# A change to a kernel

A Trainium2 kernel in Tile. Each change is traced through the code before it is run; then its result is given, and at the end why.

## The inputs

The reference program's inputs, by name, type and shape:

~~~text
x: float32 [128, 128, 128, 1]
L0_tok_w1: float32 [8, 8, 1, 64]
L0_tok_g1: float32 [64]
L0_tok_b1: float32 [64]
L0_tok_m1: float32 [64]
L0_tok_v1: float32 [64]
L0_tok_w2: float32 [4, 4, 64, 256]
L0_tok_g2: float32 [256]
L0_tok_b2: float32 [256]
L0_tok_m2: float32 [256]
L0_tok_v2: float32 [256]
L0_attn_Wq: float32 [256, 256]
L0_attn_Wk: float32 [256, 256]
L0_attn_Wv: float32 [256, 256]
L0_attn_w_mlp: float32 [32]
L0_attn_b_mlp: float32 [1]
L0_ffn_norm_w: float32 [256]
L0_ffn_router_w: float32 [4, 256]
L0_ffn_router_b: float32 [4]
L0_ffn_qkv_w: float32 [4, 192, 64]
L0_ffn_proj_w: float32 [4, 64, 64]
L0_ffn_proj_b: float32 [4, 64]
L0_ffn_out_w: float32 [256, 256]
L1_attn_Wq: float32 [256, 256]
L1_attn_bq: float32 [256]
L1_attn_Wk: float32 [256, 256]
L1_attn_bk: float32 [256]
L1_attn_Wv: float32 [256, 256]
L1_attn_bv: float32 [256]
L1_ffn_gate_w: float32 [256, 8]
L1_ffn_gate_b: float32 [8]
L1_ffn_w1: float32 [8, 256, 1024]
L1_ffn_b1: float32 [8, 1024]
L1_ffn_w2: float32 [8, 1024, 256]
L1_ffn_b2: float32 [8, 256]
~~~

## The kernel

This version passes the check below. Parts that the changes do not touch are left out, as marked.

~~~python
from contextlib import ExitStack
import numpy as np
import concourse.bass as bass
import concourse.tile as tile
from concourse import mybir
from concourse.bass_types import dram_disjoint_views
from concourse.masks import make_identity
from concourse._compat import with_exitstack
F32 = mybir.dt.float32
I32 = mybir.dt.int32
AF = mybir.ActivationFunctionType
ALU = mybir.AluOpType
AX = mybir.AxisListType
PSUM = bass.MemoryType.PSUM
DRAM = bass.MemoryType.DRAM
P = 128
B = 128
T = 64
D = 256
LN_EPS = 1e-5
BN_EPS = 1e-3
E, CAP, F = 8, 1280, 1024
# ... lines 23 to 29 left out
        self.ident = const.tile([P, P], F32, name="ident")
        make_identity(nc, self.ident)
        self.nhalf = const.tile([P, T], F32, name="nhalf")
# ... lines 33 to 39 left out
def bcast(ap, axis, n):
    v = ap.unsqueeze(axis)
    shape = list(v.shape)
    shape[axis] = n
    return v.to_broadcast(shape)
def tokenizer(c, x, w1, bn1, w2, bn2):
    tc, nc, h2 = c.tc, c.nc, c.h2
    N = B // 2
    with (
# ... lines 49 to 54 left out
        tc.tile_pool(name="tp2", bufs=3, space=PSUM) as ps2,
    ):
        rows = {}
        def load(r, eng=nc.sync):
            rows[r] = xt = xp.tile([P, 8, B], F32, tag="xt", name="xt")
            eng.dma_start(xt, x[r])
# ... lines 61 to 96 left out
                pa = ps1.tile([P, 4, B], F32, tag="pa", name="pa")
# ... lines 98 to 211 left out
def relu_attention(c, wqkv, wmlp, bmlp):
    tc, nc, h2 = c.tc, c.nc, c.h2
    NB = 16
    NP = NB // 2
    with (
        tc.tile_pool(name="aw", bufs=1) as wp,
        tc.tile_pool(name="an", bufs=2) as np_,
        tc.tile_pool(name="ab", bufs=2) as bp,
        tc.tile_pool(name="aat", bufs=1) as atp,
        tc.tile_pool(name="amv", bufs=3) as mvp,
        tc.tile_pool(name="amg", bufs=5) as mgp,
        tc.tile_pool(name="ama", bufs=3) as map_,
        tc.tile_pool(name="ae", bufs=2) as ep,
        tc.tile_pool(name="aps", bufs=2, space=PSUM) as pss,
        tc.tile_pool(name="apc", bufs=2, space=PSUM) as psc,
        tc.tile_pool(name="apq", bufs=3, space=PSUM) as psq,
        tc.tile_pool(name="apt", bufs=1, space=PSUM) as pst,
    ):
# ... lines 230 to 250 left out
                    self.mv = np_.tile([P, NP, 2], F32, tag="mv", name="mv")
# ... lines 252 to 256 left out
                    self.rs = np_.tile([P, NP], F32, tag="rs", name="rs")
# ... lines 258 to 277 left out
            def transpose(self, i):
                if i == 0:
                    self.xT = bp.tile([P, 2, NP, P], F32, tag="xT", name="xT")
                self.ps["x", i] = pt = psq.tile([P, 2, 2, P], F32, tag="pq", name="pt")
                for fc in range(2):
                    for n in range(2):
                        nc.tensor.transpose(
                            pt[:, fc, n], self.xn[:, 2 * i + n, fc * P : fc * P + P], c.ident
                        )
            def transposed(self, i, vector=False):
                copy = nc.vector.tensor_copy if vector else nc.scalar.copy
                copy(self.xT[:, :, 2 * i : 2 * i + 2], self.ps.pop(("x", i)))
# ... lines 290 to 304 left out
            def values(self, i):
                self.ps["v", i] = pv = psq.tile([P, 2, D], F32, tag="pq", name="pv")
                for j in range(2):
                    for fi in range(2):
                        nc.tensor.matmul(
                            pv[:, j],
                            self.xT[:, fi, 2 * i + j],
                            w[:, fi, 2 * D : 3 * D],
                            start=(fi == 0),
                            stop=(fi == 1),
                        )
# ... lines 316 to 375 left out
            def added(self, i):
                hv = h2[:, self.p0 + 2 * i : self.p0 + 2 * i + 2].rearrange("p n (d g) -> p n d g", g=8)
                pt = self.ps.pop(("h", i))
                nc.vector.tensor_add(hv, hv, pt.rearrange("p n (g d) -> p n d g", d=32))
        class Chunk:
# ... lines 381 to 385 left out
            def begin(self):
                self.sc = pss.tile([P, 8, T], F32, tag="sc", name="sc")
                nc.tensor.matmul(self.sc, c.ident, bcast(self.blk.kb, 1, 8), start=True, stop=False)
# ... lines 389 to 432 left out
            def transpose(self):
                self.pt = pt = pst.tile([P, 8, 64], F32, tag="pt", name="pt")
                rows = c.ident.rearrange("p (a b r) -> p b a r", b=2, r=32)
                for j in range(8):
                    for par in range(2):
                        nc.tensor.matmul(
                            pt[par * 64 : par * 64 + 64, j], self.e[:, j], rows[:, par], start=True, stop=True
                        )
            def transposed(self):
                blk, q0 = self.blk, self.q0
                if q0 == 0:
                    blk.at = atp.tile([P, 64, T], F32, tag="at", name="at")
                nc.scalar.copy(blk.at[:, :, q0 : q0 + 8], self.pt.rearrange("p q c -> p c q"))
        blocks = [Block(b0) for b0 in range(0, B, NB)]
        work = {}
        def at(n, place, *steps):
            work.setdefault((n, place), []).extend(steps)
# ... lines 450 to 608 left out
def expert_attention(c, hd, normw, wr, br, wqkv, wvT, wproj, bproj, wout):
    tc, nc, h2 = c.tc, c.nc, c.h2
    SCALE = float(1.0 / np.sqrt(np.float32(32)))
    NP = B // 2
    NB = 4
    with (
        tc.tile_pool(name="fw", bufs=1) as wp,
        tc.tile_pool(name="fb", bufs=3) as bp,
        tc.tile_pool(name="fn", bufs=2) as np_,
        tc.tile_pool(name="fv", bufs=3) as vp,
        tc.tile_pool(name="fe", bufs=4) as ep,
        tc.tile_pool(name="fps", bufs=2, space=PSUM) as pss,
        tc.tile_pool(name="fpq", bufs=4, space=PSUM) as psq,
    ):
# ... lines 623 to 633 left out
        wv = wp.tile([32, 8, 64], F32, name="wv")
# ... lines 635 to 641 left out
        one = wp.tile([P, NB], F32, name="one")
# ... lines 643 to 657 left out
        pb = psq.tile([4, D], F32, tag="pq", name="pb")
        for fc in range(2):
# ... lines 660 to 669 left out
        class Block:
            def __init__(self, p0):
                self.p0, self.gT = p0, gTs[p0 // NB % 3]
            def statistics(self, n0):
                if n0 == 0:
                    self.mv = np_.tile([P, NB, 2], F32, tag="mv", name="mv")
# ... lines 676 to 679 left out
            def factors(self):
                self.rs = rs = np_.tile([P, NB], F32, tag="rs", name="rs")
                self.ra = ra = np_.tile([P, NB], F32, tag="ra", name="ra")
                self.mr = mr = np_.tile([P, NB], F32, tag="mr", name="mr")
                mean, var = self.mv[:, :, 0], self.mv[:, :, 1]
# ... lines 685 to 702 left out
            def transpose(self, fc):
                self.pt = psq.tile([P, NB, P], F32, tag="pq", name="ptx")
                for n in range(NB):
                    nc.tensor.transpose(self.pt[:, n], self.xn[:, n, fc * P : fc * P + P], c.ident)
            def transposed(self, fc):
                if fc == 0:
                    self.xT = bp.tile([P, 2, NB, P], F32, tag="xT", name="xT")
                nc.scalar.activation(self.xT[:, fc], self.pt, AF.Copy, scale=nw[:, fc : fc + 1])
            def logits(self):
                self.pg = pg = psq.tile([P, NB, 4], F32, tag="pq", name="pg")
# ... lines 713 to 728 left out
            def gates(self):
                nc.gpsimd.tensor_mul(self.gate, self.gate, bcast(self.gm, 2, 4))
# ... lines 731 to 733 left out
            def gates_transposed(self):
                nc.scalar.copy(self.gT[0 : 4 * NB, :], self.pgt)
        class Pair:
            def __init__(self, p, blk):
# ... lines 738 to 740 left out
                self.qk = vp.tile([P, 4, 2, 2, P], F32, tag="qk", name="qk", bufs=2)
                self.v = vp.tile([P, 4, 2, D], F32, tag="v", name="v")
            def queries_keys(self, fc):
# ... lines 744 to 754 left out
            def values(self, fc):
# ... lines 756 to 767 left out
                for par in range(2):
                    copy = nc.scalar.copy if fc == 0 else nc.vector.tensor_copy
                    copy(self.v[:, 2 * fc + par], pv[par])
            def scores(self):
# ... lines 772 to 801 left out
            def transposed(self, x):
                e = self.e.pop(x)
                self.pT[x] = pT = ep.tile([P, 2, 4, P], F32, tag="pT", name="pT")
                for h in range(2):
                    pt = psq.tile([P, 4, P], F32, tag="pq", name="pt")
                    for cq in range(4):
                        i = h * 8 + cq * 2
                        nc.tensor.transpose(
                            pt[:, cq, :], e[:, i : i + 2, :].rearrange("p e s -> p (e s)"), c.ident
                        )
                    nc.scalar.copy(pT[:, h], pt)
            def mixed(self):
# ... lines 814 to 828 left out
            def output(self):
                p = self.p
                po = psq.tile([P, D], F32, tag="pq", name="po")
# ... lines 832 to 842 left out
        def at(n, place, f, *a):
            key = (n, place) if n >= 0 else "first"
            work.setdefault(key, []).append(lambda: f(*a))
# ... lines 846 to 867 left out
        with tc.manual_schedule():
# ... lines 869 to 872 left out
            for p in range(NP):
# ... lines 874 to 896 left out
                if old:
                    old.mixed()
                if new:
                    new.values(0)
                    new.values(1)
                if old:
                    old.output()
                do((p, "PE"))
                old, cur = cur, new
            for x in range(2):
                old.transposed(x)
            old.mixed()
# ... lines 909 to 916 stand in the diff
        tc.tile_pool(name="lg", bufs=2) as gp,
        tc.tile_pool(name="lh", bufs=1) as hp,
        tc.tile_pool(name="lpp", bufs=3, space=PSUM) as psp,
        tc.tile_pool(name="lpt", bufs=2, space=PSUM) as pst,
        tc.tile_pool(name="lps", bufs=1, space=PSUM) as pss,
        tc.tile_pool(name="lpo", bufs=2, space=PSUM) as pso,
    ):
        w = wp.tile([P, 2, 2 * D], F32, name="w")
        nc.scalar.dma_start(w, wqk.rearrange("(c p) n -> p c n", p=P))
        wvs = wp.tile([P, 2, D], F32, name="wvs")
        nc.scalar.dma_start(wvs, wv.rearrange("(c p) n -> p c n", p=P))
        bs = wp.tile([P, 2 * D], F32, name="bs")
# ... lines 929 to 941 stand in the diff
            nc.gpsimd.memset(share[hh * 64 : hh * 64 + 64, hh * 64 : hh * 64 + 64], 1.0 / 64)
        class Group:
            def __init__(self, g):
                self.g = g
            def load(self):
                g = self.g
                self.x = gp.tile([P, NG, D], F32, tag="x", name="x", bufs=4)
# ... lines 949 to 966 stand in the diff
                )
            def transpose(self):
                self.xT = xT = gp.tile([P, 2, NG, B], F32, tag="xT", name="xT", bufs=5)
                for fc in range(2):
                    pt = pst.tile([P, NG, B], F32, tag="pt", name="pt")
                    for j in range(NG):
                        nc.tensor.transpose(pt[:, j, :], self.x[:, j, fc * P : fc * P + P], c.ident)
                    nc.scalar.copy(xT[:, fc], pt)
        class Heads:
            def __init__(self, n, groups):
                self.n, self.groups = n, groups
            def begin(self):
# ... lines 979 to 985 stand in the diff
            def queries_keys(self, i):
                self.pq = pq = psp.tile([P, 2 * D], F32, tag="pp", name="pq")
                for fc in range(2):
                    nc.tensor.matmul(pq, self.features(i, fc), w[:, fc], start=(fc == 0), stop=(fc == 1))
            def queries_keys_kept(self, i):
                o = self.qk.rearrange("p s d (t g) -> p (s d) t g", g=8)[:, :, i, :]
                nc.vector.tensor_add(
                    o, self.pq.rearrange("p (d g) -> p d g", g=8), bs.rearrange("p (d g) -> p d g", g=8)
                )
            def values(self, j):
                if j == 0:
                    self.v = hp.tile([P, 32, P], F32, tag="v", name="v")
# ... lines 998 to 1003 left out
                nc.scalar.copy(
                    self.v[:, :, j * 16 : j * 16 + 16].rearrange("p d (t g) -> p d t g", g=8),
                    pv.rearrange("p t (d g) -> p d t g", g=8),
                )
            def values_transposed(self, k):
                if k == 0:
                    self.vT = hp.tile([P, 32, B], F32, tag="vT", name="vT")
# ... lines 1011 to 1019 stand in the diff
                    nc.vector.tensor_max(self.m, self.q[:, 0:8], self.q[:, 8:16])
                elif n < 3:
                    nc.vector.tensor_max(self.m, self.m, self.q[:, 8 * n + 8 : 8 * n + 16])
# ... lines 1023 to 1028 stand in the diff
                self.mc = hp.tile([P, 1], F32, tag="mc", name="mc")
                self.dg = hp.tile([P, P], F32, tag="dg", name="dg")
                nc.vector.tensor_reduce(self.mc, pm, AX.X, ALU.max)
                nc.vector.tensor_scalar_mul(self.dg, c.ident, self.mc)
            def spread(self):
                self.pb = pss.tile([P, P], F32, tag="ps", name="pb")
                nc.tensor.matmul(self.pb, ones, self.dg, start=True, stop=True)
            def q_less(self, n):
                x = self.q[:, 8 * n : 8 * n + 8]
                nc.vector.tensor_sub(x, x, bcast(self.pb, 1, 8))
            def q_exp(self, n):
                x = self.q[:, 16 * n : 16 * n + 16]
                nc.scalar.activation(x, x, AF.Exp)
            def k_max(self, hh):
                if hh == 0:
                    self.ks = hp.tile([P, 2, 32], F32, tag="ks", name="ks")
                nc.vector.tensor_reduce(self.ks[:, hh], self.k[:, :, hh * 64 : hh * 64 + 64], AX.X, ALU.max)
            def k_less(self, hh, n):
                x = self.k[:, 16 * n : 16 * n + 16, hh * 64 : hh * 64 + 64]
                nc.gpsimd.tensor_sub(x, x, bcast(self.ks[:, hh, 16 * n : 16 * n + 16], 2, 64))
            def k_exp(self, hh):
                x = self.k[:, :, hh * 64 : hh * 64 + 64]
                nc.scalar.activation(x, x, AF.Exp)
            def k_sum(self, hh):
# ... lines 1053 to 1065 stand in the diff
                        )
            def scores_kept(self):
                self.am = hp.tile([P, 64], F32, tag="am", name="am")
                nc.vector.tensor_copy(self.am, self.pa)
            def scores_sums(self):
                pr = pss.tile([P, 64], F32, tag="ps", name="pr")
                nc.tensor.matmul(pr, share, self.am, start=True, stop=True)
                rq = hp.tile([P, 64], F32, tag="rq", name="rq")
                nc.vector.reciprocal(rq, pr)
                nc.vector.tensor_mul(self.am, self.am, rq)
            def mixed(self, k):
                pool, tag = (psp, "pp") if self.n == 3 and k % 2 else (pso, "po")
                self.po = [pool.tile([P, 8, 64], F32, tag=tag, name="po") for hh in range(2)]
                for d in range(8):
                    for hh in range(2):
                        r = slice(hh * 64, hh * 64 + 64)
                        nc.tensor.matmul(
                            self.po[hh][:, d, :], self.vT[r, 8 * k + d, :], self.am[r, :], start=True, stop=True
                        )
            def added(self, k):
                for hh in range(2):
                    f = hh * 32 + 8 * k
                    o = self.h[:, :, f : f + 8]
                    nc.vector.tensor_add(o, o, self.po[hh].rearrange("p d n -> p n d"))
            def written(self):
                for y in (hx, out):
                    nc.sync.dma_start(y[:, :, self.n * 64 : self.n * 64 + 64], self.h)
# ... lines 1093 to 1164 stand in the diff
                y.statistics(i)
                if i == 3:
                    y.factors()
            if g + 1 < 16:
                y = groups[g + 1]
                y.normal(i)
                if i == 3:
                    y.transpose()
            if i == 3 and g + 5 < 16:
                groups[g + 5].load()
        with tc.manual_schedule():
            for g in range(4):
                groups[g].load()
            for g in range(3):
                for i in range(NG):
                    groups[g].statistics(i)
                groups[g].factors()
                if g == 0:
                    for i in range(NG):
# ... lines 1184 to 1217 stand in the diff
        self.wsum = gp.tile([P, E], F32, name="wsum")
        with c.tc.tile_pool(name="gw", bufs=1, space=PSUM) as gpp:
            pw = gpp.tile([P, E], F32, name="pw")
            for fc in range(2):
                nc.tensor.matmul(pw, self.ones, wgs[:, fc, :], start=(fc == 0), stop=(fc == 1))
            nc.vector.tensor_copy(self.wsum, pw)
        def steps(name, pattern, shape, base=0, rows=0):
            t = gp.tile(shape, F32, name=name)
# ... lines 1226 to 1229 left out
        self.ten = steps("ten", [[-1, E]], [P, E], base=E)
# ... lines 1231 to 1234 left out
        self.before = gp.tile([P, P], F32, name="before")
# ... lines 1236 to 1239 left out
        self.one = gp.tile([P, T], F32, name="one")
# ... lines 1241 to 1251 left out
def route(c, k, gfd):
    tc, nc = c.tc, c.nc
    with (
        tc.tile_pool(name="mg", bufs=1) as gp,
        tc.tile_pool(name="mn", bufs=2) as np_,
        tc.tile_pool(name="mgp", bufs=1, space=PSUM) as gpp,
    ):
        def g8(name):
            return gp.tile([P, T, E], F32, name=name)
        def g1(name):
            return gp.tile([P, T], F32, name=name)
        pb, oh, cs, dev, sq = g8("pb"), g8("oh"), g8("cs"), g8("dev"), g8("sq")
        mean, rs, var, m, gf, pos = (g1(n) for n in ("mean", "rs", "var", "m", "gf", "pos"))
        parts = k.sth.rearrange("p t n (s k) -> p t (n s) k", k=3)
        nc.vector.tensor_reduce(mean, parts[:, :, :, 1], AX.X, ALU.add)
        nc.vector.tensor_scalar_mul(mean, mean, 1.0 / 8)
        nc.vector.tensor_sub(dev, parts[:, :, :, 1], bcast(mean, 2, 8))
        nc.vector.tensor_mul(sq, dev, dev)
        nc.vector.tensor_reduce(m, sq, AX.X, ALU.add)
        nc.vector.tensor_reduce(var, parts[:, :, :, 2], AX.X, ALU.add)
        nc.vector.tensor_scalar(m, m, 1.0 / 8, LN_EPS, ALU.mult, ALU.add)
# ... lines 1273 to 1288 stand in the diff
        nc.vector.tensor_sub(pb, pb, bcast(m, 2, E))
        nc.scalar.activation(sq, pb, AF.Exp)
        nc.vector.scalar_tensor_tensor(oh, pb, 0.0, bcast(k.ten, 1, T), ALU.is_ge, ALU.mult)
        nc.vector.tensor_reduce(m, oh, AX.X, ALU.max)
        nc.vector.tensor_tensor(oh, bcast(k.ten, 1, T), bcast(m, 2, E), ALU.is_equal)
        for e in range(E):
            nc.vector.tensor_tensor_scan(cs[:, :, e], k.one, oh[:, :, e], 0.0, ALU.mult, ALU.add)
        pp = gpp.tile([P, 2, E], F32, name="pp")
        nc.tensor.matmul(pp[:, 0], k.before, cs[:, T - 1, :], start=True, stop=True)
        nc.tensor.matmul(pp[:, 1], k.ones, cs[:, T - 1, :], start=True, stop=True)
        nc.vector.tensor_reduce(gf, sq, AX.X, ALU.add)
# ... lines 1300 to 1302 left out
        full = gp.tile([P, NF, E], F32, name="full")
        nblk, end, first = (gp.tile([P, E], F32, name=n) for n in ("nblk", "end", "first"))
        past = gp.tile([P, NBLK, E], F32, name="past")
        be = gp.tile([P, NBLK + 1], F32, name="be")
        nc.vector.tensor_tensor(full, bcast(pp[:, 1], 1, NF), bcast(k.step, 2, E), ALU.is_gt)
        nc.vector.tensor_reduce(nblk, full.rearrange("p n e -> p e n"), AX.X, ALU.add)
        nc.vector.tensor_tensor_scan(end, k.one[:, 0:E], nblk, 0.0, ALU.mult, ALU.add)
# ... lines 1310 to 1316 left out
        row = gp.tile([P, 3, T], I32, name="row")
        at = gp.tile([P, 2, T], F32, name="at")
# ... lines 1319 to 1323 left out
        NQ = 8
        for t0 in range(0, T, T // NQ):
            ts = slice(t0, t0 + T // NQ)
# ... lines 1327 to 1351 left out
def experts(c, hx, gfd, out, w1, w2, b2):
# ... lines 1353 to 1357 left out
    with (
        tc.tile_pool(name="ew", bufs=1) as wp,
        tc.tile_pool(name="ex", bufs=2) as xp,
        tc.tile_pool(name="ept", bufs=2, space=PSUM) as pst,
        tc.tile_pool(name="eph", bufs=3, space=PSUM) as psh,
        tc.tile_pool(name="epo", bufs=3, space=PSUM) as pso,
        ExitStack() as nest,
    ):
        def ring(n, shape, name):
            return [wp.tile(shape, F32, name=f"{name}{i}") for i in range(n)]
# ... lines 1368 to 1375 left out
        class Block:
# ... lines 1377 to 1381 left out
            def load(self):
# ... lines 1383 to 1407 left out
            def moments(self):
                st = xp.tile([P, 2, 6], F32, tag="st", name="st")
                for r in range(2):
                    nc.vector.bn_stats(st[:, r, :], self.g[:, r, :])
                for r in range(2):
                    nc.vector.bn_aggr(self.mv[:, r, :], st[:, r, :])
                rs = self.mv[:, :, 1]
                nc.gpsimd.tensor_scalar_add(rs, rs, LN_EPS)
                nc.gpsimd.tensor_tensor(rs, rs, c.nhalf[:, 0:2], ALU.pow)
# ... lines 1417 to 1426 left out
            def transpose(self):
                pt = pst.tile([P, 2, 2, P], F32, tag="pt", name="pt")
                for r in range(2):
                    for fc in range(2):
                        nc.tensor.transpose(
                            pt[:, fc, r, :], self.xn[:, r, fc * P : fc * P + P], c.ident
                        )
                nc.vector.tensor_copy(self.xt, pt.rearrange("p c r n -> p c (r n)"))
            def hidden(self):
                self.hT = xp.tile([P, 8, BLK], F32, tag="hT", name="hT")
                for f in range(0, 8, 2):
# ... lines 1438 to 1444 left out
                    for j in range(2):
                        nc.scalar.activation(
# ... lines 1447 to 1449 left out
                            bias=self.w1[:, 2 * F + f + j : 2 * F + f + j + 1],
                        )
            def outcome(self):
                y = xp.tile([P, 2, D], F32, tag="y", name="y")
                for r in range(2):
                    po = pso.tile([P, D], F32, tag="po", name="po")
# ... lines 1456 to 1510 left out
def vit_tower(ctx: ExitStack, tc: tile.TileContext, a, out):
    const = ctx.enter_context(tc.tile_pool(name="const", bufs=1))
    dram = ctx.enter_context(tc.tile_pool(name="dram", bufs=1, space=DRAM))
    c = Ctx(tc, const)
    hd = dram.tile([B, T, D], F32, name="hd")
    hx = dram.tile([B, T, D], F32, name="hx")
    gfd = dram.tile([B * T, 1], F32, name="gfd")
    with tc.tile_pool(name="stream", bufs=1) as sp:
        c.h2 = sp.tile([P, B // 2, D], F32, name="h2")
        tokenizer(c, a["x"], a["w1"], a["bn1"], a["w2"], a["bn2"])
        relu_attention(c, a["wqkv0"], a["wmlp"], a["bmlp"])
        expert_attention(
            c, hd, a["normw"], a["wr"], a["br"], a["wqkvf"], a["wvf"], a["wproj"], a["bproj"], a["wout"]
        )
# ... lines 1525 to 1531 stand in the diff
    o = {}
    x = i["x"].reshape(B // 2, 2, 16, 8, 8, 2, 8)
    x = x.transpose(2, 5, 3, 6, 4, 1, 0).reshape(16, 2, 64, 8, B)
    ev, od = x[:, :, :, 0::2], x[:, :, :, 1::2]
    x = [np.concatenate(y, axis=2) for y in ((ev[:, 0], od[:, 0]), (od[:, 1], ev[:, 1]))]
    o["x"] = np.concatenate(x, axis=1)
    o["w1"] = i["L0_tok_w1"].reshape(64, 64)
    o["bn1"] = np.stack([i[f"L0_tok_{k}1"] for k in "gbmv"], axis=1)
    w2 = i["L0_tok_w2"].reshape(4, 4, 64, 8, 2, 8, 2).transpose(0, 1, 2, 4, 6, 3, 5).reshape(4, 4, 64, D)
    o["w2"] = np.stack([w2[:, 1::-1], w2[:, 3:1:-1]]).reshape(2, 4, P, D)
    bn2 = np.stack([i[f"L0_tok_{k}2"] for k in "gbmv"], axis=0)
    o["bn2"] = bn2.reshape(4, 8, 2, 8, 2).transpose(1, 3, 0, 2, 4).reshape(64, 4, 4)
    q, k, v = (i[f"L0_attn_W{n}"].T for n in "qkv")
    v = v.reshape(D, 32, 8).transpose(0, 2, 1).reshape(D, D)
    o["wqkv0"] = np.concatenate([q, k, v], axis=1)
    o["wmlp"] = i["L0_attn_w_mlp"].reshape(32, 1)
    o["bmlp"] = i["L0_attn_b_mlp"]
    o["normw"] = i["L0_ffn_norm_w"].reshape(2, P).T
    o["wr"] = i["L0_ffn_router_w"].T
    o["br"] = i["L0_ffn_router_b"]
    w = i["L0_ffn_qkv_w"].reshape(4, 3, 64, 64)
    o["wqkvf"] = w[:, :2].transpose(3, 1, 0, 2).reshape(64, 512)
    o["wvf"] = w[:, 2].reshape(8, 32, 64).transpose(1, 0, 2)
    o["wproj"] = i["L0_ffn_proj_w"].reshape(4, 64, 2, 32).transpose(3, 0, 2, 1).reshape(32, 8, 64)
    o["bproj"] = i["L0_ffn_proj_b"].T
    o["wout"] = i["L0_ffn_out_w"].T
    q, k, v = (i[f"L1_attn_W{n}"].T.reshape(D, 8, 32).transpose(0, 2, 1).reshape(D, D) for n in "qkv")
    o["wqk1"], o["wv1"] = np.concatenate([q, k], axis=1), v
# ... lines 1560 to 1565 stand in the diff
    o["we2"] = i["L1_ffn_w2"].reshape(8, 8, P, D).transpose(0, 2, 1, 3).reshape(8, P, 8 * D)
    o["be2"] = i["L1_ffn_b2"]
    return {k: np.ascontiguousarray(v) for k, v in o.items()}
def kernel(**inputs):
    import concourse.bacc as bacc
    from concourse.bass_utils import run_bass_kernel_spmd
    nc = bacc.Bacc("TRN2", target_bir_lowering=False, num_devices=1)
# ... lines 1573 to 1577 left out
    out = nc.dram_tensor("out", (B, T, D), F32, kind="ExternalOutput").ap()
# ... lines 1579 to 1582 left out
~~~

## The check

Each version is built for the chip and then run in the instruction-level simulator with its race detector on. The run must end, and the outputs must be finite and agree with the reference within bounds. A version can fail by a data race, a semaphore race, a deadlock, NaN or inf, wrong values, a read of memory that it has not written, or a refusal by the build. The simulator fills memory that was never written with NaN and refuses most reads of bytes that still belong to an earlier tile. Tile gives a tile its slot at its first write; tiles of one tag take their slots in the order in which the code first writes them, while other ready work may be reordered; a deadlock over slots is found when the kernel is built.

## Change 1, to the kernel above

~~~diff
--- before.py
+++ after.py
@@ -909,8 +909,9 @@
             do((NP, "ACT"))
             old.output()
         assert not work
-def linear_attention(c, hd, hx, out, lgs, sth, wqk, bqk, wv, bv, wgb):
+def linear_attention(c, hd, hx, out, k, wqk, bqk, wv, bv, wvT, bvT, wgd):
     tc, nc = c.tc, c.nc
+    lgs, sth = k.lgs, k.sth
     NG = 4
     with (
         tc.tile_pool(name="lw", bufs=1) as wp,
@@ -929,13 +930,28 @@
         nc.scalar.dma_start(bs, bqk.partition_broadcast(P))
         bvs = wp.tile([P, 32], F32, name="bvs")
         nc.scalar.dma_start(bvs, bv)
-        wgs = wp.tile([P, 4, 32], F32, name="wgs")
-        nc.gpsimd.memset(wgs, 0.0)
-        for j in range(2):
-            r = slice(j * 64, j * 64 + 64)
-            nc.scalar.dma_start(wgs[r, :, j * E : j * E + E], wgb.rearrange("(p f) e -> f p e", f=64))
-        ones = wp.tile([P, P], F32, name="ones")
-        nc.gpsimd.memset(ones, 1.0)
+        wm = wp.tile([P, 2, 8, 9, E], F32, name="wm")
+        ub = wp.tile([P, 4, E], F32, name="ub")
+        tmp = hp.tile([P, 32 * P], F32, tag="v", name="tmp")
+        nc.sync.dma_start(tmp[0:32, 0 : 8 * D], wvT)
+        nc.sync.dma_start(tmp[0:32, 8 * D : 8 * D + P], bvT)
+        nc.sync.dma_start(tmp[0:32, 9 * D : 9 * D + 64], wgd)
+        wgd = tmp[0:32, 9 * D : 9 * D + 64]
+        for fc in range(2):
+            pw = pst.tile([P, 8, 8, E], F32, tag="pt", name="pw")
+            for g in range(8):
+                o = g * D + fc * P
+                nc.tensor.matmul(pw[:, g].rearrange("p h e -> p (h e)"), tmp[0:32, o : o + P], wgd, start=True, stop=True)
+            nc.vector.tensor_copy(wm[:, fc, :, 0:8].rearrange("p h e g -> p g h e"), pw)
+            nc.vector.tensor_copy(wm[:, fc, :, 8], bcast(k.wgs[:, fc], 1, 8))
+        pw = pso.tile([P, 4, 2, E], F32, tag="po", name="pw")
+        nc.tensor.matmul(
+            pw.rearrange("p n h e -> p (n h e)"), tmp[0:32, 8 * D : 8 * D + P], wgd, start=True, stop=True
+        )
+        for hh in range(2):
+            r = slice(hh * 64, hh * 64 + 64)
+            nc.vector.tensor_copy(ub[r], pw[r, :, hh])
+        ones = k.ones
         share = wp.tile([P, P], F32, name="share")
         nc.gpsimd.memset(share, 0.0)
         for hh in range(2):
@@ -949,18 +965,20 @@
                 nc.sync.dma_start(self.x, hd[:, g * NG : g * NG + NG, :])
             def statistics(self, j):
                 if j == 0:
-                    self.mv = gp.tile([P, NG, 2], F32, tag="mv", name="mv", bufs=4)
+                    self.mv = k.mvs[:, self.g * NG : self.g * NG + NG, :]
                     self.rs = gp.tile([P, NG], F32, tag="rs", name="rs", bufs=4)
+                    self.sd = gp.tile([P, NG], F32, tag="sd", name="sd", bufs=8)
                     self.nb = gp.tile([P, NG], F32, tag="nb", name="nb", bufs=4)
                 st = gp.tile([P, 6], F32, tag="st", name="st")
                 nc.vector.bn_stats(st, self.x[:, j, :])
                 nc.vector.bn_aggr(self.mv[:, j, :], st)
             def factors(self):
                 mean, var = self.mv[:, :, 0], self.mv[:, :, 1]
-                nc.gpsimd.tensor_scalar_add(self.rs, var, LN_EPS)
-                nc.gpsimd.tensor_tensor(self.rs, self.rs, c.nhalf[:, 0:NG], ALU.pow)
+                nc.gpsimd.tensor_scalar_add(self.sd, var, LN_EPS)
+                nc.gpsimd.tensor_tensor(self.rs, self.sd, c.nhalf[:, 0:NG], ALU.pow)
                 nc.gpsimd.tensor_mul(self.nb, mean, self.rs)
                 nc.gpsimd.tensor_sub(self.nb, c.zero[:, 0:NG], self.nb)
+                nc.gpsimd.tensor_mul(self.sd, self.sd, self.rs)
             def normal(self, j):
                 nc.scalar.activation(
                     self.x[:, j], self.x[:, j], AF.Identity, bias=self.nb[:, j : j + 1], scale=self.rs[:, j : j + 1]
@@ -979,7 +997,11 @@
                 self.qk = hp.tile([P, 2, 32, P], F32, tag="qk", name="qk", bufs=2)
                 self.q, self.k = self.qk[:, 0], self.qk[:, 1]
             def load(self):
-                self.h = hp.tile([P, T, 64], F32, tag="h", name="h", bufs=2)
+                if self.n == 3:
+                    h = hp.tile([P, 2, 32, P], F32, tag="qk", name="h3", bufs=2)
+                    self.h = h[:, 0].rearrange("p d n -> p (d n)").rearrange("p (t f) -> p t f", f=64)
+                else:
+                    self.h = hp.tile([P, T, 64], F32, tag="h", name="h")
                 nc.sync.dma_start(self.h, hd[:, :, self.n * 64 : self.n * 64 + 64])
             def features(self, i, fc):
                 return self.groups[i // NG].xT[:, fc, i % NG, :]
@@ -1011,9 +1033,60 @@
                 pt = pst.tile([P, 4, B], F32, tag="pt", name="pt")
                 for j in range(4):
                     nc.tensor.transpose(pt[:, j, :], self.v[:, 4 * k + j, :], c.ident)
+                if self.n == 3 and k % 3 < 2:
+                    nc.vector.tensor_add(self.vT[:, 4 * k : 4 * k + 4], pt, bcast(bvs[:, 4 * k : 4 * k + 4], 2, B))
+                    return
                 for j in range(4):
                     d = 4 * k + j
                     nc.scalar.activation(self.vT[:, d, :], pt[:, j, :], AF.Identity, bias=bvs[:, d : d + 1])
+            def gates(self, q):
+                if q == 0:
+                    self.u = hp.tile([P, E, P], F32, tag="u", name="u", bufs=2)
+                g = self.groups[q]
+                pu = pso.tile([P, NG, 9, E], F32, tag="po", name="pu")
+                for j in range(NG):
+                    for fc in range(2):
+                        nc.tensor.matmul(
+                            pu[:, j].rearrange("p o e -> p (o e)"),
+                            g.xT[:, fc, j, :],
+                            wm[:, fc, 2 * self.n + q // 2].rearrange("p o e -> p (o e)"),
+                            start=(fc == 0),
+                            stop=(fc == 1),
+                        )
+                nc.scalar.copy(
+                    self.u.rearrange("p e (t g) -> p e t g", g=8)[:, :, q * NG : q * NG + NG],
+                    pu[:, :, 0:8].rearrange("p t e g -> p e t g"),
+                )
+                o = lgs[:, :, g.g * NG : g.g * NG + NG].rearrange("p e t -> p t e")
+                b = gp.tile([P, NG, E], F32, tag="b", name="b")
+                nc.vector.tensor_mul(b, pu[:, :, 8], bcast(g.sd, 2, E))
+                nc.vector.tensor_add(o, o, b)
+            def gates_transposed(self, k):
+                if k == 0:
+                    self.uT = hp.tile([P, E, B], F32, tag="uT", name="uT")
+                pt = pst.tile([P, 4, B], F32, tag="pt", name="pt")
+                for j in range(4):
+                    nc.tensor.transpose(pt[:, j, :], self.u[:, 4 * k + j, :], c.ident)
+                if self.n == 3:
+                    nc.vector.tensor_add(
+                        self.uT[:, 4 * k : 4 * k + 4], pt, bcast(ub[:, 3, 4 * k : 4 * k + 4], 2, B)
+                    )
+                    return
+                for j in range(4):
+                    e = 4 * k + j
+                    nc.scalar.activation(
+                        self.uT[:, e, :], pt[:, j, :], AF.Identity, bias=ub[:, self.n, e : e + 1]
+                    )
+            def gates_mixed(self):
+                self.pg = pss.tile([P, E, T], F32, tag="ps", name="pg")
+                for e in range(E):
+                    for hh in range(2):
+                        r = slice(hh * 64, hh * 64 + 64)
+                        nc.tensor.matmul(
+                            self.pg[:, e, :], self.uT[r, e, :], self.am[r, :], start=(hh == 0), stop=(hh == 1)
+                        )
+            def gates_added(self):
+                nc.vector.tensor_add(lgs, lgs, self.pg)
             def largest(self, n):
                 if n == 0:
                     self.m = hp.tile([P, 8, P], F32, tag="m", name="m")
@@ -1023,6 +1096,39 @@
                 else:
                     for s in (4, 2, 1):
                         nc.vector.tensor_max(self.m[:, 0:s], self.m[:, 0:s], self.m[:, s : 2 * s])
+            def largest_of(self, hh):
+                r = slice(hh * 64, hh * 64 + 64)
+                if hh == 0:
+                    self.m = hp.tile([P, 8, P], F32, tag="m", name="m")
+                m = self.m.rearrange("p s n -> p (s n)")[:, hh * 512 : hh * 512 + 512]
+                m = m.rearrange("p (s n) -> p s n", n=64)
+                self.mh = m
+                nc.vector.tensor_max(m, self.q[:, 0:8, r], self.q[:, 8:16, r])
+                for s in (16, 24):
+                    nc.vector.tensor_max(m, m, self.q[:, s : s + 8, r])
+                for s in (4, 2, 1):
+                    nc.vector.tensor_max(m[:, 0:s], m[:, 0:s], m[:, s : 2 * s])
+            def maximum_of(self, hh):
+                pool, tag = (pss, "ps") if hh else (pst, "pt")
+                pm = pool.tile([64, P], F32, tag=tag, name="pm")
+                nc.tensor.transpose(pm, self.mh[:, 0, :], c.ident)
+                self.mc = hp.tile([P, 1], F32, tag="mc", name="mc")
+                self.dg = hp.tile([P, P], F32, tag="dg", name="dg")
+                nc.vector.tensor_reduce(self.mc[0:64], pm, AX.X, ALU.max)
+                nc.vector.tensor_scalar_mul(self.dg[0:64, 0:64], c.ident[0:64, 0:64], self.mc[0:64])
+            def spread_of(self, hh):
+                pool, tag = (pss, "ps") if hh else (pst, "pt")
+                self.pb = pool.tile([P, 64], F32, tag=tag, name="pb")
+                nc.tensor.matmul(self.pb, ones[0:64], self.dg[0:64, 0:64], start=True, stop=True)
+            def q_less_of(self, hh, n):
+                x = self.q[:, 16 * n : 16 * n + 16, hh * 64 : hh * 64 + 64]
+                nc.vector.tensor_sub(x, x, bcast(self.pb, 1, 16))
+            def q_exp_of(self, hh, n):
+                x = self.q[:, 16 * n : 16 * n + 16, hh * 64 : hh * 64 + 64]
+                nc.scalar.activation(x, x, AF.Exp)
+            def k_exp_of(self, hh, n):
+                x = self.k[:, 16 * n : 16 * n + 16, hh * 64 : hh * 64 + 64]
+                nc.scalar.activation(x, x, AF.Exp)
             def maximum(self):
                 pm = pss.tile([P, P], F32, tag="ps", name="pm")
                 nc.tensor.transpose(pm, self.m[:, 0, :], c.ident)
@@ -1053,13 +1159,14 @@
                 nc.vector.tensor_reduce(self.ks[:, hh], self.k[:, :, hh * 64 : hh * 64 + 64], AX.X, ALU.add)
                 nc.vector.reciprocal(self.ks[:, hh], self.ks[:, hh])
             def k_over_sum(self, hh, n):
-                eng = nc.vector if self.n == 3 and hh == 1 else nc.gpsimd
+                eng = nc.vector if (hh, n) == (1, 0) else nc.gpsimd
                 x = self.k[:, 16 * n : 16 * n + 16, hh * 64 : hh * 64 + 64]
                 eng.tensor_mul(x, x, bcast(self.ks[:, hh, 16 * n : 16 * n + 16], 2, 64))
-            def scores(self):
-                self.pa = pss.tile([P, 64], F32, tag="ps", name="pa")
+            def scores(self, heads=(0, 1)):
+                if 0 in heads:
+                    self.pa = pss.tile([P, 64], F32, tag="ps", name="pa")
                 for d in range(32):
-                    for hh in range(2):
+                    for hh in heads:
                         r = slice(hh * 64, hh * 64 + 64)
                         nc.tensor.matmul(
                             self.pa[r, :], self.k[:, d, r], self.q[:, d, r], start=(d == 0), stop=(d == 31)
@@ -1093,72 +1200,113 @@
             def moments(self, n0, n):
                 for i in range(n0, n0 + n):
                     nc.vector.bn_stats(sth[:, i, self.n, :], self.h[:, i, :])
-            def transposed(self, k):
-                pt = pst.tile([P, 4, B], F32, tag="pt", name="pt")
-                for j in range(4):
-                    t = 8 * k + 2 * j
-                    nc.tensor.transpose(
-                        pt[:, j, :], self.h[:, t : t + 2, :].rearrange("p t f -> p (t f)"), c.ident
-                    )
-                hT = hp.tile([P, 4, B], F32, tag=f"hT{k % 4}", name="hT")
-                nc.scalar.copy(hT, pt)
-                if k % 4 == 0:
-                    self.hT = []
-                self.hT.append(hT)
-            def gates(self, x):
-                self.pg = pso.tile([P, 4, B], F32, tag="po", name="pg")
-                for s in range(4):
-                    nc.tensor.matmul(
-                        self.pg[s * 32 : s * 32 + 32].rearrange("p j b -> p (j b)"),
-                        wgs[:, self.n, :],
-                        self.hT[s].rearrange("p j b -> p (j b)"),
-                        start=True,
-                        stop=True,
-                    )
-            def gates_added(self, x):
-                if self.n == 0:
-                    nc.vector.tensor_copy(lgs[:, x], self.pg)
-                else:
-                    nc.vector.tensor_add(lgs[:, x], lgs[:, x], self.pg)
         groups = [Group(g) for g in range(16)]
         heads = [Heads(n, groups[4 * n : 4 * n + 4]) for n in range(4)]
         work = {}
         def at(n, i, f, *a):
             work.setdefault((n, i), []).append(lambda: f(*a))
-        for n, x in enumerate(heads):
+        for n, x in enumerate(heads[0:3]):
             m = n + 1
-            for i in range(3):
-                at(m, i // 2, x.largest, i)
-            at(m, 1, x.largest, 3)
-            at(m, 2, x.maximum)
-            at(m, 2, x.k_max, 0)
-            at(m, 3, x.spread)
-            at(m, 3, x.k_max, 1)
+            if n > 0:
+                y = heads[n - 1]
+                for i in range(4):
+                    at(n + i // 2, (15, 15, 0, 1)[i], y.moments, 16 * i, 16)
+            at(m, 3, x.load)
             for i in range(4):
-                at(m, 3 + i // 2, x.k_less, i // 2, i % 2)
-                at(m, 4 + i // 2, x.q_less, i)
+                at(m, 2 + i // 2, x.largest, i)
+            at(m, 4, x.maximum)
+            at(m, 4, x.k_max, 0)
+            at(m, 5, x.k_less, 0, 0)
+            at(m, 5, x.k_less, 0, 1)
+            at(m, 5, x.spread)
+            at(m, 5, x.k_max, 1)
+            at(m, 6, x.k_less, 1, 0)
+            at(m, 6, x.k_less, 1, 1)
+            for i in range(4):
+                at(m, (5, 6, 6, 7)[i], x.q_less, i)
             for hh in range(2):
-                at(m, 5 + hh, x.k_exp, hh)
-                at(m, 6 + hh, x.q_exp, hh)
-                at(m, 6 + hh, x.k_sum, hh)
-                at(m, 7 + hh, x.k_over_sum, hh, 0)
-                at(m, 7 + hh, x.k_over_sum, hh, 1)
-            for k, i in enumerate((0, 0, 1, 1, 2, 3, 4, 5)):
-                at(m, i + (4 if n == 3 else 0), x.values_transposed, k)
+                at(m, 6 + hh, x.k_exp, hh)
+                at(m, 7 + hh, x.q_exp, hh)
+                at(m, 7 + hh, x.k_sum, hh)
+                at(m, 8 + hh, x.k_over_sum, hh, 1)
+                at(m, 8 + hh, x.k_over_sum, hh, 0)
+            for i, t in enumerate((0, 0, 1, 1, 2, 3, 4, 5)):
+                at(m, t, x.values_transposed, i)
+            for i in range(2):
+                at(m, 8 + i, x.gates_transposed, i)
             at(m, 10, x.scores)
+            if m == 3:
+                at(m, 10, heads[3].k_max, 0)
             at(m, 10, x.scores_kept)
             at(m, 11, x.scores_sums)
-            for k in range(4):
-                at(m, 11 + k, x.mixed, k)
-                at(m, 12 + k, x.added, k)
+            for i in range(4):
+                at(m, 11 + i, x.mixed, i)
+                at(m, 12 + i, x.added, i)
+            at(m, 12, x.gates_mixed)
+            at(m, 13, x.gates_added)
             at(m, 15, x.written)
-            for k in range(8):
-                at(m + 1, 1 + k, x.transposed, k)
-            for k in range(4):
-                at(m + 1, 8 + k, x.moments, 16 * k, 16)
-            for k in range(2):
-                at(m + 1, 4 + 4 * k, x.gates, k)
-                at(m + 1, 5 + 4 * k, x.gates_added, k)
+        x = heads[3]
+        at(3, 9, x.largest_of, 0)
+        at(3, 11, x.load)
+        at(3, 11, x.maximum_of, 0)
+        at(3, 12, x.spread_of, 0)
+        for i in range(2):
+            at(3, 11, x.k_less, 0, i)
+            at(3, 12 + i, x.q_less_of, 0, i)
+            at(3, 13, x.k_exp_of, 0, i)
+            at(3, 14, x.q_exp_of, 0, i)
+            at(3, 15, x.k_over_sum, 0, i)
+        at(3, 14, x.k_sum, 0)
+        for n, x in enumerate(heads):
+            for q in range(4):
+                at(n, (1, 5, 9, 15)[q], x.gates, q)
+        def last():
+            x, y = heads[3], heads[2]
+            x.k_max(1)
+            x.values(0)
+            x.k_less(1, 0)
+            x.k_less(1, 1)
+            x.largest_of(1)
+            x.values(1)
+            x.values(2)
+            x.k_exp_of(1, 0)
+            x.maximum_of(1)
+            x.values(3)
+            x.k_exp_of(1, 1)
+            x.spread_of(1)
+            x.q_less_of(1, 0)
+            x.values(4)
+            x.q_exp_of(1, 0)
+            x.q_less_of(1, 1)
+            x.k_sum(1)
+            x.values(5)
+            x.q_exp_of(1, 1)
+            x.k_over_sum(1, 1)
+            x.k_over_sum(1, 0)
+            x.values(6)
+            y.moments(0, 16)
+            x.scores((0,))
+            x.values(7)
+            y.moments(16, 8)
+            x.scores((1,))
+            x.scores_kept()
+            x.gates_transposed(0)
+            x.scores_sums()
+            x.gates_transposed(1)
+            for k_ in range(8):
+                x.values_transposed(k_)
+            x.gates_mixed()
+            x.mixed(0)
+            x.gates_added()
+            y.moments(24, 8)
+            for k_ in range(4):
+                x.added(k_)
+                if k_ < 3:
+                    x.mixed(k_ + 1)
+                    y.moments(32 + 8 * k_, 8)
+            x.written()
+            y.moments(56, 8)
+            x.moments(0, 64)
         def prepare(g, i):
             if g + 3 < 16:
                 y = groups[g + 3]
@@ -1184,34 +1332,28 @@
                         groups[0].normal(i)
                     groups[0].transpose()
             groups[4].load()
-            for n in range(6):
-                x = heads[n] if n < 4 else None
-                if x:
-                    x.begin()
+            for n, x in enumerate(heads):
+                x.begin()
                 for i in range(16):
-                    if x:
-                        x.queries_keys(i)
-                        prepare(4 * n + i // NG, i % NG)
-                        if i == 8:
-                            x.load()
+                    x.queries_keys(i)
+                    prepare(4 * n + i // NG, i % NG)
                     for step in work.pop((n, i), ()):
                         step()
-                    if x:
-                        x.queries_keys_kept(i)
-                        if n < 3 and i in (6, 7, 8, 10, 11, 12, 14, 15):
-                            x.values((6, 7, 8, 10, 11, 12, 14, 15).index(i))
-                    elif n == 4 and i < 4:
-                        heads[3].values(2 * i)
-                        heads[3].values(2 * i + 1)
+                    x.queries_keys_kept(i)
+                    if n < 3 and i in (6, 7, 8, 10, 11, 12, 14, 15):
+                        x.values((6, 7, 8, 10, 11, 12, 14, 15).index(i))
+            last()
         assert not work
 class Routing:
     def __init__(self, c, gp, wg, bg):
         nc = c.nc
-        self.lgs = gp.tile([P, 2, 4, B], F32, name="lgs")
+        self.lgs = gp.tile([P, E, T], F32, name="lgs")
+        nc.gpsimd.memset(self.lgs, 0.0)
+        self.mvs = gp.tile([P, T, 2], F32, name="mvs")
         self.sth = gp.tile([P, T, 4, 6], F32, name="sth")
         self.bgs = gp.tile([P, E], F32, name="bgs")
         nc.sync.dma_start(self.bgs, bg.partition_broadcast(P))
-        wgs = gp.tile([P, 2, E], F32, name="wgs")
+        self.wgs = wgs = gp.tile([P, 2, E], F32, name="wgs")
         nc.sync.dma_start(wgs, wg.rearrange("(c p) e -> p c e", p=P))
         self.ones = gp.tile([P, P], F32, name="ones")
         nc.gpsimd.memset(self.ones, 1.0)
@@ -1273,16 +1415,9 @@
         nc.vector.tensor_scalar_mul(var, var, 1.0 / D)
         nc.vector.tensor_add(var, var, m)
         inverse_root(c, var, rs, m)
-        pl = gpp.tile([P, 2, 4, 4, 32], F32, name="pl")
-        for x in range(2):
-            for j in range(4):
-                nc.tensor.transpose(pl[:, x, j].rearrange("p s n -> p (s n)"), k.lgs[:, x, j, :], c.ident)
+        nc.vector.tensor_sub(mean, mean, k.mvs[:, :, 0])
         nc.vector.tensor_mul(dev, bcast(k.wsum, 1, T), bcast(mean, 2, E))
-        for x in range(2):
-            ts = slice(x * 32, x * 32 + 32)
-            o, i = (y[:, ts, :].rearrange("p (s j n) e -> p j s (n e)", s=4, j=4) for y in (pb, dev))
-            for j in range(4):
-                nc.vector.tensor_sub(o[:, j], pl[:, x, j, :, 0 : 2 * E], i[:, j])
+        nc.vector.tensor_sub(pb, k.lgs.rearrange("p e t -> p t e"), dev)
         nc.vector.tensor_mul(pb, pb, bcast(rs, 2, E))
         nc.vector.tensor_add(pb, pb, bcast(k.bgs, 1, T))
         nc.vector.tensor_reduce(m, pb, AX.X, ALU.max)
@@ -1525,7 +1660,9 @@
     c.tables(ctx.enter_context(tc.tile_pool(name="tables", bufs=1)))
     with tc.tile_pool(name="gate", bufs=1) as gp:
         k = Routing(c, gp, a["wg"], a["bg"])
-        linear_attention(c, hd, hx, out, k.lgs, k.sth, a["wqk1"], a["bqk1"], a["wv1"], a["bv1"], a["wg"])
+        linear_attention(
+            c, hd, hx, out, k, a["wqk1"], a["bqk1"], a["wv1"], a["bv1"], a["wvT1"], a["bvT1"], a["wgd"]
+        )
         route(c, k, gfd)
     experts(c, hx, gfd, out, a["we1"], a["we2"], a["be2"])
 def layout(**i):
@@ -1560,6 +1697,9 @@
     q, k = (i[f"L1_attn_b{n}"].reshape(8, 32).T.reshape(D) for n in "qk")
     o["bqk1"] = np.concatenate([q, k])
     o["bv1"] = np.tile(i["L1_attn_bv"].reshape(8, 32), (16, 1))
+    o["wvT1"] = i["L1_attn_Wv"].reshape(8, 32, D).transpose(1, 0, 2).reshape(32, 8 * D)
+    o["bvT1"] = o["bv1"].T
+    o["wgd"] = i["L1_ffn_gate_w"].reshape(8, 32, E).transpose(1, 0, 2).reshape(32, 8 * E)
     o["wg"], o["bg"] = i["L1_ffn_gate_w"], i["L1_ffn_gate_b"]
     w = i["L1_ffn_w1"].reshape(8, 2, P, F).transpose(0, 2, 1, 3).reshape(8, P, 2 * F)
     o["we1"] = np.concatenate([w, i["L1_ffn_b1"].reshape(8, 8, P).transpose(0, 2, 1)], axis=2)
~~~

### Trace

1. Hunks in order.
- Signature: takes `k`, `wvT`, `bvT`, `wgd`; `lgs, sth = k.lgs, k.sth`.
- Setup: `wgs` and the local `ones` go. New `wm` [P,2,8,9,E], `ub` [P,4,E], `tmp` (tag "v", pool lh), `pw` in `pst` "pt" and `pso` "po"; `ones = k.ones`.
- `statistics`/`factors`: `mv` is a view of `k.mvs`; new `sd`, bufs=8.
- `Heads.load`: tag "h" drops to one slot; n==3 takes a "qk" slot.
- `values_transposed`: VectorE bias path. New `gates` (`u`, `pu` in "po", `b`), `gates_transposed` (`uT`, "pt"), `gates_mixed` (`pg` in "ps"), `gates_added`.
- New `*_of` half-head functions: `pm`, `pb` in "ps" or "pt"; tags m, mc, dg.
- `k_over_sum` engine; `scores(heads)`.
- Old `transposed`/`gates` removed; new schedule and `last()`.
- Main loop runs n = 0..3, then `last()`.
- `Routing`: `lgs` [P,E,T] zeroed, `mvs`, `self.wgs`.
- `route`: `pl` removed, logits read from `k.lgs`.
- Call and `layout`: `wvT1`, `bvT1`, `wgd`.

2. Setup. The DMAs write `tmp[0:32]` columns 0:2048, 2048:2176 and 2304:2368, inside 4096. The matmuls read `o : o + P` with largest o = 7·256+128 = 1920, ending at 2048, plus the two other ranges. Every read is of loaded bytes. The first `pw` is 8·8·8·4 = 2048 B, one bank; its eight groups have start and stop on disjoint columns. `wm[:, fc, :, 0:8]` and `wm[:, fc, :, 8]` cover all 9 rows, and `ub[r]` covers both halves. The declaration of the three new DRAM inputs falls in lines 1573 to 1577, left out. `tmp` is last read in setup, so `values(0)` of head 0 gets the "v" slot.

3. PSUM total. Pools: 3+2+1+2 = 8 banks. `pu` is 4·72·4 = 1152 B, `pg` is 8·64·4 = 2048 B, `pm` 512 B, `pb` 256 B. All use existing tags, so the count stays 8.

4. SBUF per partition. Added: `wm` 4608 B, `u` 2×4096, `uT` 4096, `sd`, `b`, `ub`, `mvs` about 1 KiB. Removed: one `h` slot 16384 B, four `hT` 8192 B, `wgs` and `ones` 1024 B, `mv`. `lgs` halves to 2048 B. The total shrinks.

5. Are inputs of `gates` written first? `gates(q)` runs at (n, 1/5/9/15) on group 4n+q, whose `xT` `queries_keys` already reads at i = 4q..4q+3. `sd` comes from `factors`, at most four groups live against 8 slots. Each `pu[:, j]` group finishes fc=0,1 before the next start. `u` gets t = 0..15 over q = 0..3. Heads 0 to 2 read it at (m,8),(m,9); head n+2 first writes at (n+2,1), later, so two slots suffice. `lgs` is zeroed before `tensor_add(o, o, b)`, and `mvs` is written for all 16 groups before `route`.

6. Slot "ps" (one bank), trip m=3. `pm` at 4, read in `maximum`. `pb` at 5, read by `q_less` at 5,6,6,7. `pa` at 10, `pr` at 11, `pg` at 12, read at 13. Head 3's hh=0 tiles use "pt". In `last()`: `pm`, `pb` (both `q_less_of` before `scores((0,))`), `pa`, `pr`, `pg`. Each tile's readers precede the next first write.

7. Slot "pt" (two banks) at n=3. `maximum_of(0)` at 11 reads its `pm` at once. `pb` at 12 is read at 12 and 13. `prepare` transposes at i==3 mod 4 need g+1<16: at i=11, g=14 gives the last one, before `pm`. No cycle forms.

8. Slots "h", "qk", "po". `h` of head 0: loaded (1,3), moments of y=heads[0] are scheduled for n=1 at (1,15),(1,15),(2,0),(2,1). At (1,15) the list holds head 0's `added(3)` and `written` first (registered at n=0), then the moments. Head 1 loads at (2,3), after. Head 2's `h` lives to `last()`. `h3` at (3,11) needs head 2's qk slot, last read by `scores` at (3,10). In "po": `mixed(i)` takes both slots at 11+i, after `added(i-1)` in the same list; `gates(3)` at 15 follows `added(3)`. This schedule closes.

9. Half-head timing. hh=0 reads columns 0:64 = (t g) with t = 0..7, written by `queries_keys_kept` up to i=7, before (3,9). `k_max(0)` at (3,10) precedes `k_less` at 11; `k_sum` at 14 follows `k_exp_of` at 13. hh=1 runs after i=15. `mc[0:64]` and `dg[0:64, 0:64]` are the only parts read. `scores((0,))` and `scores((1,))` write partitions 0:64 and 64:128, different quadrants, so the accumulation bits are independent.

10. `gates_mixed`. The lines are `self.pg[:, e, :], self.uT[r, e, :], self.am[r, :], start=(hh == 0), stop=(hh == 1)`. For e=0: hh=0 takes operands from partitions 0:64, hh=1 from partitions 64:128, contraction 64 each. Both write `pg[:, 0, :]`, all 128 partitions, 64 fp32 columns, one bank. The Trainium skill, "TensorE: Matmul & The Clock Gate", states that the row position comes from the operands' start partition and that matmuls in distinct row groups run concurrently. So these are row tiles 0 and 64, alternating 16 times up to e=7. Does anything separate them? They are neighbours on TensorE with no instruction between; Tile gives two TensorE instructions queue order only, which does not cover row tiles. The Trainium skill, "PSUM — Partial Sum Buffer", states that different row tiles may not access one bank at once, that software must synchronise them, and that such writes to one bank and quadrant raise the collision at four or more fp32 columns. The passing `mixed` has the same operand slices but writes `self.po[hh]`, one bank per row tile. `gates_mixed` has one tile. This is a bank conflict, first at (1,12).

11. Other new matmuls. Setup uses rows 0:32 throughout; `spread_of` is a single matmul on rows 0:64; `gates` uses full rows. None mixes row tiles in a bank.

12. Engines and values. GpSimd touches only SBUF (`sd`, `k`, `ks`, `lgs` memset). VectorE instructions take one PSUM input each, and `tensor_copy(ub[r], pw[r, :, hh])` keeps partitions aligned. `sd` = (var+eps)^0.5, so `b` = (x − mean_x)·wg; `mean − mvs` corrects `dev` accordingly. Head index 2n+hh matches `2 * self.n + q // 2` and `ub`'s (n h). The arithmetic is consistent.

13. Weighing. Slots, space, operands and values close on printed lines. The one fault is step 10: two row tiles writing one PSUM bank back to back, present on every schedule. Whether the builder refuses or serialises this is not printed, which leaves some doubt. The expected outcome is a PSUM bank conflict reported at the first `gates_mixed`.

Verdict before the run: it fails with a data race (chance of passing: 17 in 100).

### Result

The version failed with a data race.

~~~text
PsumBankConflict: PSUM bank conflict (core 0): PE WRITE(pg_25852) and the earlier PE WRITE(pg_25852) both use PSUM bank 5, partitions 0-31, and nothing orders them: the earlier instruction is PE instruction #15703 and engine PE is only synchronized with PE instructions through #15680. PSUM collision: two Tensor Engine matmuls from different row tiles (stationary operands at SBUF partitions 0 and 64, tiling mode 64x128) write the same PSUM bank quadrant (partitions 0-127 and 0-127) without ordering. The PE array runs different row tiles of one tiling mode concurrently; on trn2 this is NRT error 1004 (PSUM_COLLISION) at 4 or more fp32 columns per matmul and silently wrong sums at 1-2 columns.
Prior Instruction I-25853 :  PE Matmult out=[dt.float32@pg_25852_set:[[512, 128], [1, 64]]] in=[dt.float32@am_25756_set:[[64, 64], [1, 64]], dt.float32@uT_25635_set:[[1024, 64], [1, 128]]] start_tensor_calc=True stop_tensor_calc=False tile_size=(64, 128) tile_position=(0, 0) 
Current Instruction I-25854 :  PE Matmult out=[dt.float32@pg_25852_set:[[512, 128], [1, 64]]] in=[dt.float32@am_25756_set+4096:[[64, 64], [1, 64]], dt.float32@uT_25635_set+65536:[[1024, 64], [1, 128]]] start_tensor_calc=False stop_tensor_calc=True tile_size=(64, 128) tile_position=(64, 0) 
~~~

## Trying a fix

Step 10 found this fault: it predicted a bank conflict in `gates_mixed`. I-25853 is the `hh == 0` matmul at tile_position (0, 0), and I-25854 is the `hh == 1` one at (64, 0). Both write the first 64 columns of `pg_25852`, in bank 5. A repair has to remove or separate the row tiles.

~~~diff
--- before.py
+++ after.py
@@ -1081,9 +1081,5 @@
                 self.pg = pss.tile([P, E, T], F32, tag="ps", name="pg")
                 for e in range(E):
-                    for hh in range(2):
-                        r = slice(hh * 64, hh * 64 + 64)
-                        nc.tensor.matmul(
-                            self.pg[:, e, :], self.uT[r, e, :], self.am[r, :], start=(hh == 0), stop=(hh == 1)
-                        )
+                    nc.tensor.matmul(self.pg[:, e, :], self.uT[:, e, :], self.am, start=True, stop=True)
             def gates_added(self):
                 nc.vector.tensor_add(lgs, lgs, self.pg)
~~~

The two products differ only in partitions 0:64 and 64:128, and their sum is one contraction over all 128, which `uT` and `am` fill. Each `e` now has one full-row matmul, so no row tiles share the bank. `mixed` keeps one bank per row tile. No tile, slot or byte is added. What remains is a fault that the early stop hid, in the last head's schedule or in the gate values; the trace's arithmetic makes that unlikely. Chance of passing: 88 in 100.

The patched version passed the check.

The run confirms that the patched version passes in the simulator; it was not run on a chip. The patch cures the fault: each `e` now has one matmul over all 128 partitions, so no second row tile writes the bank of `pg`. It gives up the pair of row tiles per `e`, and no part of what the change computes.

## Why change 1 failed

The rule that decides the case is in the Trainium skill, "PSUM — Partial Sum Buffer": different row tiles may not access one bank at once, and software must synchronise them. Queue order does not do so. Before the change, `mixed` kept to the rule by writing `self.po[hh]`, one bank per row tile.

A chip would be harmed too (not run): 64 columns exceed the 4 at which that page measures error 1004.

The trace in hindsight. Step 10 decided the case and holds: it found the two row tiles in the one bank of `pg` before the run.

The result settles step 13's doubt: the build neither refused nor serialised the pair. Step 2 rested on left-out lines for the new DRAM inputs; the build accepted them. The patched version differs from the failing one in `gates_mixed` alone and passes, so the slots, space and values of the rest of the change raise no fault in the simulator.

To carry over. When a change adds matmuls whose operands start at different partitions (0 and 64 here), check that no two row tiles of one tiling mode write the same PSUM bank quadrant unless something beyond queue order orders the writes. Giving each row tile its own PSUM tile is one way to ensure this. Halves that accumulate into the same output can be one matmul contracting over all 128 partitions.
